# A change to a kernel

A Trainium2 kernel in raw Bass. Each change is traced through the code before it is run; then its result is given, and at the end why.

## The inputs

The reference program's inputs, by name, type and shape:

~~~text
x: float32 [6250, 128]
src: int32 [206250]
dst: int32 [206250]
edge_attr_48: float32 [206250, 48]
L0_gnn_w_self: float32 [128, 128]
L0_gnn_w_neigh: float32 [128, 128]
L0_gnn_b_neigh: float32 [128]
L1_gnn_Wl: float32 [128, 128]
L1_gnn_bl: float32 [128]
L1_gnn_Wr: float32 [128, 128]
L1_gnn_gn_weight: float32 [128]
L1_gnn_gn_bias: float32 [128]
L1_gnn_mean_scale: float32 [128]
L2_gnn_W: float32 [3, 128, 128]
L2_gnn_att_src: float32 [3, 4, 32]
L2_gnn_att_dst: float32 [3, 4, 32]
L2_gnn_bias: float32 [3, 128]
L3_gnn_u: float32 [64, 16]
L3_gnn_W1: float32 [288, 256]
L3_gnn_b1: float32 [256]
L3_gnn_W2: float32 [256, 128]
L3_gnn_b2: float32 [128]
~~~

## The kernel

This version passes the check below. Parts that the changes do not touch are left out, as marked.

~~~python
from collections import namedtuple
from contextlib import ExitStack
import concourse.bass as bass
from concourse import mybir
P = 128
D = 128
HEADS = 4
HC = D // HEADS
HW = HC + 1
AW = HEADS * HW
ROW = AW + HEADS
LAYERS = 3
# ... lines 13 to 15 left out
ROUND = 8
GROUP = 32
TG = 7
SD_W = 2 * P + 4
EPS = 1e-5
SLOPE = 0.2
PARTS = 3
LEAD = 8
BATCH = 4
# ... lines 25 to 31 left out
CELL_GROUP = 128 // SUB
# ... lines 33 to 39 left out
I32 = mybir.dt.int32
BF16 = mybir.dt.bfloat16
ALU = mybir.AluOpType
ACT = mybir.ActivationFunctionType
# ... lines 44 to 49 stand in the diff
    tiles = -(-nodes // (P * TG)) * TG
    chunks = -(-edges // P)
    slots = -(-(chunks + tiles - 1) // (2 * GROUP)) * 2 * GROUP
    blocks = slots // P if slots % P == 0 else slots // P + 1
# ... lines 54 to 56 left out
def build_graph_network(nc, g, a, out):
    NT, NS, NB, NR, NG = g.tiles, g.slots, g.blocks, g.rows, g.groups
    NTG = NT // TG
    KB = g.cell_blocks
    CG = KB * P // CELL_GROUP
    PER_BLOCK = P // CELL_GROUP
    CELLS = NT * SUB
    BW = CELLS * CELL_GROUP
    FREE = 1
    STEPS = GROUP // BATCH + 1
# ... lines 67 to 72 stand in the diff
    dst_rows = nc.dram_tensor("dst_rows", [NR + GROUP, P], BF16).ap()
    slot_masks = nc.dram_tensor("slot_masks", [3, NR + GROUP], F32).ap()
    segment_flags = nc.dram_tensor("segment_flags", [2, NR * P], BF16).ap()
    x_saved = nc.dram_tensor("x_saved", [NT * P, D], F32).ap()
    edge_stats = nc.dram_tensor("edge_stats", [NR * P, 2 * EA], F32).ap()
    with ExitStack() as ctx:
        def sb(name, shape, dt=F32):
            return ctx.enter_context(nc.sbuf_tensor(name, shape, dt))
        def sem(name):
            return ctx.enter_context(nc.semaphore(name))
        def sems(stage, names):
            return namedtuple(stage, names)(*[sem(f"{stage}_{n}") for n in names.split()])
        ctx.enter_context(nc.allow_non_contiguous_dma(reason="tables of indices, a few KB"))
# ... lines 86 to 92 stand in the diff
            taken[0] += size
            return arena[:, taken[0] - size:taken[0]]
        x_mem = sb("x_mem", [P, max(NT * D, P * KB + 2 * CELL_GROUP)])
        X = x_mem[:, 0:NT * D].rearrange("p (t d) -> p t d", d=D)
        H = carve(NT * ROW).rearrange("p (t w) -> p t w", w=ROW)
        acc = sb("acc", [P, NT * ROW])
        dst_local = sb("dst_local", [P, NR + 2 * GROUP])
        src_of = sb("src_of", [P, NR + 2 * GROUP])
        last_edge = sb("last_edge", [P, NR + 2 * GROUP], BF16)
# ... lines 102 to 108 stand in the diff
        node_stat = sb("node_stat", [P, 6, NT])
        degree, inv_degree, has_edge, no_edge_far, real_node, rows_before = (
            node_stat[:, k, :] for k in range(6))
        last_row = sb("last_row", [P, NT], I32)
# ... lines 113 to 119 left out
        acc_at = sb("acc_at", [1, CG + 4], I32)
# ... lines 121 to 127 left out
        w_att = sb("w_att", [D, LAYERS, D + 2 * HEADS])
        att_vec = sb("att_vec", [D, LAYERS, 2 * HEADS])
# ... lines 130 to 133 left out
        att_bias = sb("att_bias", [P, LAYERS, D])
# ... lines 135 to 137 left out
        WEIGHTS = 2 * LAYERS * HEADS + 18 + LAYERS
        GW = TG * D
        scratch_mem = carve(SCRATCH)
# ... lines 141 to 148 left out
        cat = over(6 * GW, P, TG, 3 * EA)
        ln_stats = sb("ln_stats", [P, TG, 6])
        ln_mean_var = sb("ln_mean_var", [P, TG, 2])
        ln_root = sb("ln_root", [P, 2, TG])
# ... lines 153 to 158 stand in the diff
        ea_sum = x_mem[0:2 * EA, 3 * SCAN:4 * SCAN]
        ea_flag = x_mem[0:2 * EA, 4 * SCAN:6 * SCAN].bitcast(BF16).rearrange("p (b m e) -> p b m e", b=2, m=2)
        ea_out = x_mem[:, 6 * SCAN:6 * SCAN + 4 * SCAN_CHUNKS * 2 * EA].rearrange(
            "p (b s c w) -> p b s c w", b=2, s=2, c=SCAN_CHUNKS)
        ea_now = bank[0:2 * EA, 0, 0:SCAN]
        half_of = sb("half_of", [2, 2 * EA], BF16)
        bound = sb("bound", [P, 2], I32)
# ... lines 166 to 183 left out
        big = gathered[:, :, :].rearrange("p a b -> p (a b)")
        at = 2 * NB * P
        sd_row = big[:, at:at + NB * SD_W].bitcast(I32).rearrange("p (k c) -> p k c", k=NB)
        dst_row = big[:, at + NB * SD_W:at + NB * (SD_W + P + 1)].rearrange("p (k c) -> p k c", k=NB)
        def part(n):
            return big[:, n * NB * P:(n + 1) * NB * P]
        src_now, edge_now, edge_before = (part(n).bitcast(I32).rearrange("p (k c) -> p k c", k=NB) for n in (2, 3, 4))
        edge_cmp = part(1).bitcast(I32).rearrange("p (k c) -> p k c", k=NB)
        sel = part(0)[:, 0:4 * P].rearrange("p (r q) -> p r q", r=4)
        pick_f = pick[:, :, :].rearrange("p a b -> p (a b)")
# ... lines 194 to 198 left out
        half = NB * (P + 1) + P
        dst_bf = scratch_mem[:, half:half + NB * P // 2].bitcast(BF16).rearrange("p (k c) -> p k c", k=NB)
        dst_tail = scratch_mem[0:GROUP, half + NB * P // 2:half + (NB + 1) * P // 2].bitcast(BF16)
        tile_cols = over(half + (NB + 1) * P // 2, P, NB, 33)
        w_turned = over(4 * GW, P, LAYERS, P)
        cell_now = [acc_f[:, n * NB * P:(n + 1) * NB * P].bitcast(I32).rearrange("p (k c) -> p k c", k=NB)
# ... lines 205 to 208 left out
        for home in (acc, dst_local, src_of):
            n = min(KB - first, (NT * ROW if home is acc else NR) // (2 * P))
# ... lines 211 to 221 left out
        Hp = carve(NT * PW // 2 + NT * PW % 2).bitcast(BF16)[:, 0:NT * PW].rearrange("p (t w) -> p t w", w=PW)
        cell_mem = [carve(BW // 2).bitcast(BF16) for _ in range(BUFS)]
        hot_src = carve(RING * P // 2).bitcast(BF16).rearrange("p (r e t) -> p r e t", e=P, t=PAIR)
        hot_cell = carve(RING * CELLS // 2).bitcast(BF16).rearrange("p (r e t) -> p r e t", e=CELLS, t=PAIR)
        place = carve(2 * P)
        folded = carve(D + 2)
        assert taken[0] <= ARENA
        masks_row = scratch_mem[0:1, 0:3 * (NR + GROUP)].rearrange("p (m n) -> p m n", m=3)
        line_a, line_b, line_c, line_d = (acc[0:1, n * NR:(n + 1) * NR] for n in range(4))
# ... lines 231 to 234 left out
        EARLY = GROUP * ROW // D
# ... lines 236 to 242 left out
        iota_nodes = sb("iota_nodes", [P, NT], I32)
# ... lines 244 to 248 left out
        win = over(4 * GW + LAYERS * P, P, 4, PER_BLOCK * KB).rearrange("p n (r k) -> p n r k", r=PER_BLOCK)
        chunk_idx = sb("chunk_idx", [P, SLOTS], I32)
        int_tmp = sb("int_tmp", [P, 2, NB], I32)
        win_i = over(4 * GW + LAYERS * P + 4 * PER_BLOCK * KB, P, PER_BLOCK * KB).bitcast(I32)
        sub_at = sb("sub_at", [P, 5])
        iota_i = over(GW, P, KEYS).bitcast(I32)
        quad = over(GW + 4 * P, P, P + 1)
        quad_i = over(GW + 6 * P - 16, P, P + 1).bitcast(I32)
        line_i = over(2 * GW + P, P, KEYS).bitcast(I32)
        iota_s = sb("iota_s", [P, 1 + KB], I32)
        acc_t = acc[:, :].rearrange("p (t w) -> p t w", w=ROW)
# ... lines 260 to 269 left out
        pre = sems("pre", "x_loaded weights_loaded tables_loaded zeroed iota merged kept prefixed spread cells_made "
                          "cells_stored dst_kept dst_stored indexed cells_gathered rows_gathered keyed turned_c copied_c "
# ... lines 272 to 274 left out
        d0 = sems("d0", "begun made cells kept moved0 moved1 moved2 moved3 summed folded joined added keyed")
        d1 = sems("d1", "summed folded joined added")
        tick = sem("pool_tick")
        pe_tick = sem("tensor_tick")
        dve_tick = sem("vector_tick")
        act_tick = sem("scalar_tick")
        table_stored = sem("table_stored")
# ... lines 282 to 284 left out
        n2 = sems("n2", "scaled turned copied product gelu joined gathered_sums colsum centred squares "
                        "summed colvar colroot norm_ready x_done")
        n3 = sems("n3", "scored weights weighed own_ready summed joined elu next turned copied hidden relu "
                        "product added stats_gathered stored")
        st = sems("stats", "x_kept loaded0 loaded1 placed scanned turned copied stored0 stored1 carried "
                           "carry_spread bound_loaded joined x_back")
# ... lines 291 to 296 stand in the diff
        UNITS = CELL_GROUP // UNIT
        BLOCKS_AT_ONCE = BUFS // PER_BLOCK
        assert CB * BUFS == CG and NT % (UNITS - 1) == 0
        SECOND = NT // (UNITS - 1)
# ... lines 301 to 303 left out
        RNG = GROUP // ROUND
        BACK_AT, SCALE_AT, ENDS_AT, CROSS_AT = 0, P, GROUP * PARTS * HEADS, GROUP * PARTS * HEADS + 2 * GROUP
        def region(k):
            return bank[:, 4 + k % (2 * BATCH) // 2, k % 2 * ROW:(k % 2 + 1) * ROW]
        SCANS = NR // (2 * SCAN_CHUNKS)
        SCANS_PER_GROUP = SCANS // (STATS_LAYERS * NG)
        assert SCANS_PER_GROUP * STATS_LAYERS * NG == SCANS and SCANS_PER_GROUP == 2
# ... lines 311 to 316 stand in the diff
                for step, by in steps:
                    if not isinstance(i, int) or 0 <= i + by < NTG:
                        step(i + by)
            ahead = max(by for _, by in steps)
# ... lines 321 to 328 left out
        def _(sp):
            sp.dma_start(edge_now, a["dst_line"][1:1 + NR * P].rearrange("(k q e) -> q k e", q=P, e=P)
# ... lines 331 to 335 left out
            sp.dma_start(edge_before, a["dst_line"][0:NR * P].rearrange("(k q e) -> q k e", q=P, e=P)
# ... lines 337 to 341 left out
            for n in range(LAYERS):
# ... lines 343 to 365 left out
            for n in range(LAYERS):
                sp.dma_start(att_bias[:, n, :], a["att_bias"][n, :].unsqueeze(0).to_broadcast([P, D])
                             ).then_inc(pre.weights_loaded, 16)
                weights += 1
            assert weights == WEIGHTS
# ... lines 371 to 376 stand in the diff
                             ).then_inc(pre.flags_stored, 16)
            sp.wait_ge(pre.changes, 1)
            sp.dma_start(change_rows.rearrange("(k q) e -> q k e", q=P), change
                         ).then_inc(pre.changes_stored, 16)
            sp.wait_ge(pre.dst_kept, 1)
            sp.dma_start(dst_rows[0:NR, :].rearrange("(k q) e -> q k e", q=P), dst_bf).then_inc(pre.dst_stored, 16)
            sp.dma_start(dst_rows[NR:NR + GROUP, :], dst_tail).then_inc(pre.dst_stored, 16)
# ... lines 384 to 391 left out
            def scan_loads(n, group, q):
                r = n * (NG * 2) + group * 2 + q
                sp.wait_ge(st.scanned, r - 1 + FREE)
                sp.dma_start(ea_in[:, q, :], a["edge_attr"][:, bass.ds(r * SCAN, SCAN)]).then_inc(st_loaded[q], 16)
                for half in range(2):
                    sp.dma_start(ea_flag[half * EA:(half + 1) * EA, q, :, :],
                                 segment_flags[:, bass.ds(half * EH + r * SCAN, SCAN)].unsqueeze(0)
# ... lines 399 to 410 left out
            with sp.Fori(0, CB - 1) as it:
                for f in range(BUFS):
                    sp.wait_ge(d1.summed, it * BUFS + f + 1)
                    sp.dma_start(cell_mem[f], cells_of(it * BUFS + f + BUFS)).then_inc(cells_moved[f], 16)
            with sp.Fori(0, NTG) as i:
                sp.wait_ge(tab.rows, 0 * NTG + i + 1 + FREE)
                sp.wait_ge(tab.parts, 0 * NTG + i + 1 + FREE)
# ... lines 418 to 424 stand in the diff
            def load_flags(slot, b):
                for view, col in ((start_flag, 0), (end_flag, 1)):
                    sp.dma_start(view[:, b, :].rearrange("s (h e) -> s h e", h=HEADS),
                                 change_rows[bass.ds(slot, GROUP), col:col + P].unsqueeze(1)
                                 .to_broadcast([GROUP, HEADS, P])).then_inc(att_flags[b], 16)
# ... lines 430 to 435 stand in the diff
            sp.wait_ge(pre.flags_stored, 32)
            for n in range(LAYERS):
                load_dst(0)
                for b in range(2):
                    load_flags(b * GROUP, b)
                if n < STATS_LAYERS:
                    for q in range(2):
# ... lines 443 to 455 stand in the diff
                if n < STATS_LAYERS:
                    for q in range(2):
                        scan_loads(n, NG - 1, q)
                if n < LAYERS - 1:
# ... lines 460 to 464 left out
            sp.wait_ge(att.summed, (LAYERS * NG + 1) * NBATCH)
            sp.dma_start(X_LAST[:, 0:EARLY, :], x_kept[:, 0:EARLY, :]).then_inc(st.x_back, 16)
            sp.wait_ge(att.summed, (LAYERS * NG + 2) * NBATCH)
# ... lines 468 to 474 left out
        def _(pool):
# ... lines 476 to 482 left out
            for k in range(KB):
                pool.indirect_dma_start(cell_row(k), None, edge_cells,
                                        bass.IndirectOffsetOnAxis(chunk_idx[:, k:k + 1], 0)
                                        ).then_inc(pre.cells_gathered, 16)
            pool.wait_ge(pre.edge_flags, 1)
            for k in range(NB):
                pool.indirect_dma_start(sd_row[:, k, :], None, a["chunks"],
                                        bass.IndirectOffsetOnAxis(chunk_idx[:, KB + k:KB + k + 1], 0)
                                        ).then_inc(pre.rows_gathered, 16)
            def own_rows(eng, n, i):
                eng.tensor_tensor(xc[:, :, :].rearrange("p t (h c) -> p t h c", h=HEADS),
                                  H[:, bass.ds(i * TG, TG), 0:AW].rearrange("p t (h c) -> p t h c",
# ... lines 495 to 506 left out
            def node_stats(i):
                for t in range(i * TG, (i + 1) * TG):
                    pool.indirect_dma_start(node_stats_in[:, t, :], None, edge_stats,
                                            bass.IndirectOffsetOnAxis(last_row[:, t:t + 1], 0)
# ... lines 511 to 536 left out
                pool.tensor_tensor(x_group, x_group, out_group, ALU.add).then_inc(n2.x_done, 1)
            for n in range(LAYERS):
                pool.wait_ge(table_stored, (n + 1) * 16 * NTG)
                if n == 0:
# ... lines 541 to 554 stand in the diff
                        pool.sem_inc(n3.summed, FREE)
                    pool.wait_ge(n3.weighed, n + 1)
                    if n == STATS_LAYERS - 1:
                        for i in range(NTG):
                            pool.wait_ge(n3.summed, n * NTG + i + FREE)
# ... lines 560 to 566 left out
                    else:
                        with pool.Fori(0, NTG) as i:
                            pool.wait_ge(n3.summed, n * NTG + i + FREE)
# ... lines 570 to 572 left out
        def _(act):
# ... lines 574 to 585 left out
            def scan_place(n, group, q):
                r = n * (NG * 2) + group * 2 + q
                act.wait_ge(st_loaded[q], 48 * (n * NG + 1) + group * 48)
# ... lines 589 to 596 left out
            def table_out(k, i):
                act.wait_ge(tab.product, k * NTG + i + 1)
                act.sem_inc(act_tick, 1)
                nc.scalar.copy(H[:, bass.ds(i * TG, TG), 0:AW].rearrange("p t (h c) -> p t h c",
# ... lines 601 to 620 left out
            nc.scalar.copy(dst_local[:, 0:NR], rows_a[:, 0:NR]).then_inc(pre.copied_a, 1)
            nc.scalar.copy(src_of[:, 0:NR], rows_b[:, 0:NR]).then_inc(pre.copied_a, 1)
# ... lines 623 to 635 left out
            def scan_copy(n, group, q, m):
                r = n * (NG * 2) + group * 2 + q
                act.wait_ge(st.turned, r * 2 + m + 1 + 2 * FREE)
                if m == 0:
                    act.wait_ge(st_stored[q], 32 * (n * NG + FREE) + group * 32)
# ... lines 641 to 643 left out
                if m == 1:
                    act.wait_ge(st.copied, r * 2 + 2 + 2 * FREE)
                    act.sem_inc(act_tick, 1)
                    for half in range(2):
                        act.dma_start(edge_stats.rearrange("(c e) w -> e c w", e=P)[
                            :, bass.ds(half * (NR // 2) + r * SCAN_CHUNKS, SCAN_CHUNKS), :],
                            ea_out[:, q, half, :, :]).then_inc(st_stored[q], 16)
# ... lines 651 to 664 left out
            act.sem_inc(n2.summed, FREE)
            with act.Fori(0, NTG) as i:
                act.wait_ge(n2.centred, i + 1)
                act.wait_ge(n2.summed, i + FREE)
# ... lines 669 to 679 left out
            def act_picks(where, slot):
                for k in range(ROUND):
                    nc.scalar.activation(pick_dist[:, k, :], col_index[:, :], ACT.Abs, scale=-1.0,
                                         bias=dst_local[:, bass.ds(slot + k, 1)])
                act.drain()
                nc.scalar.activation(pick[:, where:where + ROUND, :], pick_dist[:, :, :], ACT.Relu, scale=-1.0,
# ... lines 686 to 696 left out
            for n in range(LAYERS):
                for b in range(2):
                    nc.scalar.copy(staged_idx[:, b * GROUP:(b + 1) * GROUP],
                                   src_of[:, b * GROUP:(b + 1) * GROUP]).then_inc(att.staged, 1)
                if n == 0:
                    for stored in st_stored:
                        act.sem_inc(stored, 32 * FREE)
# ... lines 704 to 710 stand in the diff
                    act.wait_ge(att.shifted, head + 1)
                    nc.scalar.activation(prob, score[:, :, :], ACT.Exp).then_inc(att.prob, 1)
                    act.wait_ge(att.scale_rows, head + 1)
                    nc.scalar.activation(old_scale[:, :], bank[:, 3, SCALE_AT:SCALE_AT + HEADS], ACT.Exp
                                         ).then_inc(att.scale, 1)
                def act_group(it, b, head, ahead):
# ... lines 717 to 719 left out
                    for q in range(RNG):
# ... lines 721 to 726 left out
                        if head and q == 3:
                            act_exps(n * NG + g + 1, 1 - b)
                        if head:
                            act.wait_ge(att.summed, (n * NG + g + 2) * NBATCH + (q + 1) * (ROUND // BATCH))
                            act_picks(q * ROUND, it * (2 * GROUP) + (b + 1) * GROUP + q * ROUND)
                        if ahead and q < 2:
                            build_pick_t(n * NG + g + 3, q)
# ... lines 734 to 736 left out
                for part_no in range(2):
                    build_pick_t(n * NG + 1, part_no)
                for part_no in range(2):
                    build_pick_t(n * NG + 2, part_no)
                stage(0, 0, 0)
                act_exps(n * NG, 0)
                for it in range(PAIRS - 1):
                    for b in range(2):
                        act_group(it, b, True, True)
                act_group(PAIRS - 1, 0, True, False)
                act_group(PAIRS - 1, 1, False, False)
# ... lines 748 to 751 left out
                def exp_min(i):
                    act.wait_ge(n3.summed, n * NTG + i + 1 + FREE)
# ... lines 754 to 758 left out
                if n < LAYERS - 1:
# ... lines 760 to 782 left out
        def _(pe):
# ... lines 784 to 799 left out
            for n in range(LAYERS):
                pe.transpose(bank[:, n, 0:P], w_att[:, n, 0:D], ident[:, :]).then_inc(pre.w_made, 1)
            pe.wait_ge(pre.w_kept, 1)
            for n in range(LAYERS):
# ... lines 804 to 843 left out
            second_stage(BUFS - 1, 0, range(NT), 3 * D + 1).then_inc(d0.summed, 1)
# ... lines 845 to 847 left out
            with pe.Fori(0, CB) as it:
                for f in range(BUFS):
                    for u in range(UNITS):
# ... lines 851 to 863 left out
                        if u == UNITS - 1:
                            mm.then_inc(d0.summed, 1)
# ... lines 866 to 871 left out
            second_stage(BUFS - 1, 1, range(NT), 3 * D + 1).then_inc(d0.summed, 1)
# ... lines 873 to 890 left out
            def two_products(s, i, taken, w_own, w_mean, bias):
                pe.wait_ge(s.copied, 2 * i + 2)
                pe.wait_ge(taken, i + FREE)
                for t in range(TG):
                    pe.matmul(cols(4, t), tr_a[:, t, :], w_own, start=True, stop=False)
                    mm = pe.matmul(cols(4, t), tr_b[:, t, :], w_mean, start=False, stop=bias is None)
                    if bias is not None:
# ... lines 898 to 912 left out
            with pe.Fori(0, CB) as it:
                for f in range(BUFS):
# ... lines 915 to 920 left out
                    second_stage(f, f % 2, range(NT // 2, NT), 3 * D).then_inc(d1.summed, 1)
# ... lines 922 to 961 left out
            for n in range(LAYERS):
                def score_quarter(j, slot):
                    _, at = nc.values_load_multi_w_load_instructions(
                        offsets[32:33, bass.ds(slot + 4 * j, 4)], engines=[PE_E], min_val=0,
                        max_val=(NT - 1) * PARTS * HEADS, skip_runtime_bounds_check_because=BOUNDED)
                    for k in range(4 * j, 4 * j + 4):
                        mm = pe.matmul(bank[:, 2, k * PARTS * HEADS:(k + 1) * PARTS * HEADS], pick_t[:, k, :],
                                       dst_parts[:, bass.ds(at[k % 4], PARTS * HEADS)], start=True, stop=True)
                    if j == QG - 1:
                        mm.then_inc(att.dst_scored, 1)
                def scan_turn(n, group, q, m):
                    r = n * (NG * 2) + group * 2 + q
# ... lines 974 to 990 left out
                def turn_scores(head):
                    pe.wait_ge(att.scored, head + 1)
# ... lines 993 to 995 left out
                def turn_ends(head):
                    pe.wait_ge(att.firsts, head + 1)
# ... lines 998 to 1002 left out
                def turn_crossings(head):
                    pe.wait_ge(att.crossed, head + 1)
# ... lines 1005 to 1008 left out
                def turn_maxima(head):
                    pe.wait_ge(att.maxima, head + 1)
# ... lines 1011 to 1015 left out
                def spread_scale(head):
                    pe.wait_ge(att.picked, head * RNG + 1)
                    pe.wait_ge(att.used, head + 1)
                    pe.matmul(bank[:, 3, SCALE_AT:SCALE_AT + HEADS], pick[0:1, 0, :], log_scale[:, :],
                              start=True, stop=True).then_inc(att.scale_rows, 1)
                def score_some(first, last, slot, turned):
                    for j in range(first, last):
# ... lines 1023 to 1035 stand in the diff
                    g = it * 2 + b
# ... lines 1037 to 1043 stand in the diff
                            turn_ends(G + 1)
                        if head and m == 4:
                            turn_crossings(G + 1)
                        if head and m == 5:
                            turn_maxima(G + 1)
                        if n < STATS_LAYERS and m in (4, 5):
                            scan_turn(n, g, 0, m - 4)
                        if ahead and m == 5:
                            score_some(0, 2, slot, (G + 2) * 2)
                        if ahead and m == 6:
                            score_some(2, 5, slot, (G + 2) * 2)
                    if head:
                        spread_scale(G + 1)
                    if n < STATS_LAYERS:
                        scan_turn(n, g, 1, 0)
                    if ahead:
                        score_some(5, QG, slot, (G + 2) * 2)
                    if n < STATS_LAYERS:
                        scan_turn(n, g, 1, 1)
                score_some(0, QG, 0, n * NG * 2)
                turn_scores(n * NG)
                turn_ends(n * NG)
                turn_crossings(n * NG)
                turn_maxima(n * NG)
                score_some(0, QG, GROUP, (n * NG + 1) * 2)
                spread_scale(n * NG)
                for it in range(PAIRS - 1):
                    for b in range(2):
                        pe_group(it, b, True, True)
                pe_group(PAIRS - 1, 0, True, False)
                pe_group(PAIRS - 1, 1, False, False)
                if n < LAYERS - 1:
                    table_rows(n3.elu, n * NTG + FREE, n + 1, n + 1)
            pe.sem_inc(n3.added, FREE)
            with pe.Fori(0, NTG) as i:
# ... lines 1079 to 1093 left out
                half = TG * P // 2
                for m in range(2):
                    for c in range(2):
                        for part_no, (rows, tr) in enumerate(((P, tr_a), (2 * EA, tr_b), (EA, tr_c))):
                            mm = pe.matmul(bank[:, 6 * (1 - m) + c, 0:half],
                                           w1[0:rows, part_no, m * P:(m + 1) * P],
                                           tr[0:rows, :, :].rearrange("p t n -> p (t n)")[:, c * half:(c + 1) * half],
# ... lines 1101 to 1109 left out
        def _(dve):
# ... lines 1111 to 1213 left out
            dve.tensor_scalar(acc_at[:, 3:3 + CG].rearrange("p (k r) -> p r k", r=PER_BLOCK), win[0:1, 2, :, :], float(ROW), None,
# ... lines 1215 to 1256 left out
            dve.wait_ge(pre.w_made, LAYERS)
            dve.tensor_copy(w_turned[:, :, :], bank[:, 0:LAYERS, 0:P]).then_inc(pre.w_kept, 1)
            dve.wait_ge(pre.w_made, 2 * LAYERS + 2)
            dve.tensor_copy(w_att[:, :, D:D + 2 * HEADS], bank[:, 4:4 + LAYERS, 0:2 * HEADS])
# ... lines 1261 to 1263 left out
            dve.wait_ge(pre.rows_gathered, 16 * NB)
            dve.wait_ge(pre.cells_stored, 16)
            dve.tensor_copy(src_row, sd_row[:, :, 0:P])
            dve.tensor_copy(dst_row, sd_row[:, :, P:2 * P + 1])
# ... lines 1268 to 1285 left out
            dve.memset(dst_local[:, NR:], -1.0)
            dve.memset(src_of[:, NR:], 0.0)
            dve.memset(last_edge[:, NR:], 0.0)
            dve.memset(offsets[:, :], 0)
            then()
            dve.wait_ge(pre.turned, 4 * NB)
            dve.tensor_copy(last_edge[:, 0:NR], rows_a[:, 0:NR]).then_inc(pre.copied_b, 1)
            dve.tensor_scalar(offsets[0:1, 0:NR], rows_b[0:1, 0:NR], float(ROW), None, ALU.mult)
            dve.tensor_scalar(offsets[32:33, 0:NR], rows_b[32:33, 0:NR], float(PARTS * HEADS), None, ALU.mult
                              ).then_inc(pre.copied_b, 1)
            dve.wait_ge(pre.changes_stored, 16)
            dve.wait_ge(pre.dst_stored, 32)
            dve.wait_ge(pre.flags_stored, 32)
            then()
            dve.memset(acc[:, :], 0.0)
            dve.memset(cell_mem[BUFS - 1], 0.0)
            dve.memset(place[:, :], 0.0)
            dve.memset(folded[:, :], 0.0).then_inc(d0.begun, 1)
            then()
            def put_sum(group, joined, added, width):
                _, at = nc.values_load_multi_w_load_instructions(
                    acc_at[0:1, bass.ds(group, 1)], engines=[DVE_E], min_val=0, max_val=(NT - 2) * ROW,
                    skip_runtime_bounds_check_because=BOUNDED)
                dve.wait_ge(joined[0], joined[1])
                dve.wait_ge(added[0], added[1])
                rows = acc[:, bass.ds(at[0], 2 * ROW)].rearrange("p (t w) -> p t w", t=2)[:, :, 0:width]
                dve.tensor_tensor(rows, rows, bank[:, 6, :].rearrange("p (t w) -> p t w", t=2)[:, :, 0:width], ALU.add
                                  ).then_inc(added[0], 1)
            def fold(group, b, summed, width):
                dve.tensor_scalar(place[:, :], col256[:, :], rel_node[:, bass.ds(group, 1)], None, ALU.is_equal)
                dve.wait_ge(summed[0], summed[1])
# ... lines 1317 to 1324 left out
            with dve.Fori(0, CB) as it:
                for f in range(BUFS):
                    group = it * BUFS + f
                    block, at = f // PER_BLOCK, f % PER_BLOCK * CELL_GROUP
                    dve.tensor_copy(now[:, f % 2, :, :],
                                    key_lo[:, bass.ds(it * (2 * P * BLOCKS_AT_ONCE), 2 * P * BLOCKS_AT_ONCE)].rearrange(
                                        "p (k x s) -> p k x s", k=BLOCKS_AT_ONCE, x=2)[:, block, :, at:at + CELL_GROUP])
                    then()
                    for u in range(UNITS):
# ... lines 1334 to 1345 left out
                        if u == 4:
                            fold(group, f % 2, (d0.summed, group + 1), D + 1).then_inc(d0.folded, 1)
            then()
            dve.sem_inc(d0.keyed, 1)
            for k in range(3):
                put_sum(CG + k, (d0.joined, CG + 1 + k), (d0.added, CG + 1 + k), D + 1)
                if k < 2:
                    fold(CG + k, k, (d0.summed, CG + 1 + k), D + 1).then_inc(d0.folded, 1)
# ... lines 1354 to 1356 left out
            def scan_edges(n, group, q):
                r = n * (NG * 2) + group * 2 + q
# ... lines 1359 to 1440 left out
            dve.tensor_copy(line_c, rows_a[0:1, 0:NR])
            dve.tensor_copy(line_d, rows_b[0:1, 0:NR])
            then()
            dve.tensor_tensor(line_a[:, 1:NR], line_c[:, 1:NR], line_d[:, 0:NR - 1], ALU.is_equal)
            dve.tensor_tensor(line_b[:, 0:NR], line_c, line_d, ALU.is_equal)
            then()
            dve.tensor_tensor(line_c, line_a[:, 0:NR], line_b[:, 0:NR], ALU.mult)
            dve.tensor_tensor(line_d[:, 0:NR - 1], line_a[:, 1:NR], line_b[:, 0:NR - 1], ALU.mult)
            then()
            dve.tensor_scalar(masks_row[:, 0, 0:NR], line_a[:, 0:NR], 1.0, -FAR, ALU.subtract, ALU.mult)
            dve.tensor_scalar(masks_row[:, 1, 0:NR], line_c, 1.0, -FAR, ALU.subtract, ALU.mult)
            dve.tensor_scalar(masks_row[:, 2, 0:NR - 1], line_d[:, 0:NR - 1], 1.0, -FAR, ALU.subtract, ALU.mult
# ... lines 1453 to 1460 left out
            with dve.Fori(0, CB) as it:
                for f in range(BUFS):
                    group = it * BUFS + f
                    put_sum(group + 2, (d1.joined, group + 1), (d1.added, group + 1), D)
                    fold(group + 2, f % 2, (d1.summed, group + 1), D).then_inc(d1.folded, 1)
# ... lines 1466 to 1505 left out
            if NTG > 2:
                with dve.Fori(0, NTG - 2) as i:
                    centre(i + 1).then_inc(n2.centred, 1)
                    sum_squares(i).then_inc(n2.summed, 1)
# ... lines 1510 to 1513 left out
            for i in range(max(NTG - 2, 0), NTG):
                then()
                sums = sum_squares(i)
                sums.then_inc(n2.summed if i < NTG - 1 else n2.gathered_sums, 1)
# ... lines 1518 to 1525 left out
            def table_parts(k, i):
# ... lines 1527 to 1531 left out
                dve.tensor_copy(H[:, bass.ds(i * TG, TG), AW:ROW], scores[:, :, 0:HEADS])
                dve.tensor_copy(H[:, bass.ds(i * TG, TG), 0:AW].rearrange(
# ... lines 1534 to 1557 left out
            edp = bank[:, 2, 0:GROUP * PARTS * HEADS].rearrange("p (s m h) -> p h s m", m=PARTS, h=HEADS)
            back = bank[:, 3, BACK_AT:BACK_AT + P].rearrange("p (h s) -> p h s", h=HEADS)
            grp = bank[0:GROUP, 3, :]
            for n in range(LAYERS):
                if n:
# ... lines 1563 to 1579 stand in the diff
                                             ).then_inc(att.scored, 1)
                def first_scans(head, b, use):
                    dve.wait_ge(att_flags[b], 48 * (n * PAIRS + 1) + use * 48)
                    dve.wait_ge(att.score_rows, head + 1)
# ... lines 1584 to 1586 left out
                def carries(head, b):
                    dve.wait_ge(att.ends, head + 1)
# ... lines 1589 to 1598 left out
                def last_scans(head, b):
                    dve.wait_ge(att.cross_rows, head + 1)
# ... lines 1601 to 1605 left out
                    then()
                    dve.tensor_tensor(grp[:, P - 1::P], grp[:, P - 1::P], cross_rows[:, HEADS:2 * HEADS], ALU.max)
                    then()
                    dve.tensor_tensor_scan(grp, start_flag[:, b, :], grp, FAR, ALU.add, ALU.max)
# ... lines 1610 to 1623 stand in the diff
                    _, at = nc.values_load_multi_w_load_instructions(
                        offsets[0:1, bass.ds(slot, 1)], engines=[DVE_E], min_val=0, max_val=(NT - 1) * ROW,
                        skip_runtime_bounds_check_because=BOUNDED)
                    then()
                    dve.wait_ge(att.scale, G + 1)
                    first = acc[:, bass.ds(at[0], AW)].rearrange("p (h c) -> p h c", h=HEADS)
                    dve.tensor_tensor(first, first, old_scale[:, :].unsqueeze(2).to_broadcast([P, HEADS, HW]),
# ... lines 1631 to 1638 stand in the diff
                def add_batch(G, slot, m):
                    _, at = nc.values_load_multi_w_load_instructions(
                        offsets[0:1, bass.ds(slot + m * BATCH, BATCH)], engines=[DVE_E], min_val=0,
                        max_val=(NT - 1) * ROW, skip_runtime_bounds_check_because=BOUNDED)
                    dve.wait_ge(att.summed, (G + 2) * NBATCH + m + 1)
                    dve.sem_inc(dve_tick, 1)
                    for k in range(BATCH):
                        row = acc[:, bass.ds(at[k], ROW)]
                        then()
                        done = dve.tensor_tensor(row, row, region(m * BATCH + k), ALU.add)
                    done.then_inc(att.added, 1)
                def dve_group(it, b, head, ahead):
                    g = it * 2 + b
                    G = n * NG + g
# ... lines 1653 to 1663 stand in the diff
                        if head and m == 1:
                            first_scans(G + 1, 1 - b, use)
                        if head and m == 2:
                            carries(G + 1, 1 - b)
# ... lines 1668 to 1674 stand in the diff
                    join_streams()
                score_edges(n * NG, 0, 0)
                first_scans(n * NG, 0, 0)
                carries(n * NG, 0)
                last_scans(n * NG, 0)
                shift_scores(n * NG, 0, 0)
                for it in range(PAIRS - 1):
                    for b in range(2):
                        dve_group(it, b, True, True)
                dve_group(PAIRS - 1, 0, True, False)
                dve_group(PAIRS - 1, 1, False, False)
                then()
                dve.wait_ge(att.dst_scored, (n + 1) * NG)
                if n == STATS_LAYERS - 1:
                    keep_carry()
                def heads(v):
                    return v[:, :, 0:AW].rearrange("p t (h c) -> p t h c", h=HEADS)
                dve.tensor_tensor(att_w[:, 0, :, :], H[:, :, AW:ROW], score_t, ALU.add)
                dve.tensor_tensor(att_w[:, 2, :, :], acc_t[:, :, AW:ROW],
# ... lines 1694 to 1714 left out
                def weigh_sums(i):
# ... lines 1716 to 1718 left out
                    if n == LAYERS - 1:
# ... lines 1720 to 1732 left out
                    done.then_inc(n3.summed, 1)
# ... lines 1734 to 1738 left out
                if n < LAYERS - 1:
# ... lines 1740 to 1783 left out
def kernel(x, src, dst, edge_attr_48, L0_gnn_w_self, L0_gnn_w_neigh, L0_gnn_b_neigh, L1_gnn_Wl, L1_gnn_bl,
# ... lines 1785 to 1812 left out
    for name in _ARGS:
        v = np.ascontiguousarray(arrays[name])
        feeds[f"in_{name}"] = v
        aps[name] = nc.dram_tensor(f"in_{name}", v.shape, mybir.dt.from_np(v.dtype), kind="ExternalInput").ap()
    out = nc.dram_tensor("out_x", (g.tiles * P, D), F32, kind="ExternalOutput").ap()
# ... lines 1818 to 1820 left out
~~~

## The check

Each version is built for the chip and then run in the instruction-level simulator with its race detector on. The run must end, and the outputs must be finite and agree with the reference within bounds. A version can fail by a data race, a semaphore race, a deadlock, NaN or inf, wrong values, a read of memory that it has not written, or a refusal by the build. The simulator fills memory that was never written with NaN and refuses most reads of bytes that still belong to an earlier tile.

## Change 1, to the kernel above

~~~diff
--- before.py
+++ after.py
@@ -44,6 +44,7 @@
 AX = mybir.AxisListType
 DVE_E = mybir.EngineType.DVE
 PE_E = mybir.EngineType.PE
+SP_E = mybir.EngineType.SP
 BOUNDED = "tile indices are clamped to the last tile when the table is made"
 Geometry = namedtuple("Geometry", "nodes edges tiles chunks slots blocks rows groups cell_blocks")
 def geometry(nodes, edges):
@@ -67,6 +68,7 @@
     NBATCH = GROUP // BATCH
     FREE_REGIONS = 1 + FREE
     table = nc.dram_tensor("row_table", [NT * P, ROW], F32).ap()
+    slot_src = nc.dram_tensor("slot_src", [NR, P], I32).ap()
     edge_cells = nc.dram_tensor("edge_cells", [NR, 2 * P], F32).ap()
     cell_rows = nc.dram_tensor("cell_rows", [CG, P, BW], BF16).ap()
     change_rows = nc.dram_tensor("change_rows", [NR, P + 1], F32).ap()
@@ -86,7 +88,7 @@
         bank = ctx.enter_context(nc.psum_tensor("bank", [P, 8, 512], F32))
         SCRATCH = 6 * TG * D + 3 * TG * EA
         DENSE = NT * PW // 2 + 1 + BUFS * BW // 2 + RING * (P + CELLS) // 2 + 2 * P + D + 2
-        ARENA = max(NT * ROW + 2 * GROUP * ROW + GROUP * P + SCRATCH, DENSE)
+        ARENA = max(NT * ROW + (2 * GROUP + 1) * ROW + GROUP * P + SCRATCH, DENSE)
         arena = sb("arena", [P, ARENA])
         taken = [0]
         def carve(size):
@@ -102,7 +104,7 @@
         offsets = sb("offsets", [64, NR + 2 * GROUP], I32)
         dst_score = sb("dst_score", [P, NT * HEADS])
         dst_parts = sb("dst_parts", [P, NT * PARTS * HEADS], BF16)
-        gathered = carve(2 * GROUP * ROW).rearrange("p (k w) -> p k w", w=ROW)
+        gathered = carve((2 * GROUP + 1) * ROW).rearrange("p (k w) -> p k w", w=ROW)
         pick = carve(GROUP * P).rearrange("p (k e) -> p k e", e=P)
         staged_idx = sb("staged_idx", [P, 2 * GROUP], I32)
         pick_dist = sb("pick_dist", [P, ROUND, P], BF16)
@@ -153,6 +155,7 @@
         ln_coef = sb("ln_coef", [P, 2, TG])
         rest = sb("rest", [P, TG, HEADS])
         minus_one = sb("minus_one", [P, 1])
+        row_at = sb("row_at", [1, 2, P], I32)
         minus_part = sb("minus_part", [P, 1])
         ea_in = x_mem[0:2 * EA, 0:2 * SCAN].rearrange("p (b e) -> p b e", b=2)
         ea_max = x_mem[0:2 * EA, 2 * SCAN:3 * SCAN]
@@ -291,6 +294,8 @@
         att = sems("att", "staged picked rows_loaded turned dst_scored summed added flags0 flags1 "
                           "scored score_rows firsts ends crossed cross_rows maxima max_back shifted prob "
                           "log_scale scale_rows scale weighted used")
+        att_ordered = [[sem(f"att{n}_ordered{b}") for b in range(2)] for n in range(LAYERS)]
+        rows_told = sem("rows_told")
         att_gathered = [[sem(f"att{n}_gathered{b}") for b in range(2)] for n in range(LAYERS)]
         cells_moved = [d0.moved0, d0.moved1, d0.moved2, d0.moved3]
         CB = CG // BUFS
@@ -311,6 +316,14 @@
         EH = NR * P // 2
         PAIRS = NG // 2
         QG = GROUP // 4
+        def first_slot(g):
+            return GROUP + 1 if g % 2 else g // 2 % 2
+        def ordered_slot(g):
+            return None if g % 2 or g == 0 else (0, GROUP - 1)[g // 2 % 2]
+        def landed(g):
+            return sum(GROUP - (ordered_slot(k) is not None) for k in range(g % 2, g + 1, 2))
+        def ordered(g):
+            return P * sum(ordered_slot(k) is not None for k in range(g % 4, g + 1, 4))
         block = ctx.enter_context(nc.Block())
         def over_groups(eng, steps):
             def run(i):
@@ -371,6 +384,9 @@
             def store_rows(i):
                 sp.dma_start(table.rearrange("(t p) w -> p t w", p=P)[:, bass.ds(i * TG, TG), :],
                              H[:, bass.ds(i * TG, TG), :]).then_inc(table_stored, 16)
+            sp.wait_ge(pre.rows_gathered, 16 * NB)
+            sp.dma_start(slot_src.rearrange("(k q) e -> q k e", q=P), sd_row[:, :, 0:P]
+                         ).then_inc(pre.dst_stored, 16)
             sp.wait_ge(pre.edge_flags, 1)
             for m, flags in enumerate((flag_a, flag_b)):
                 sp.dma_start(segment_flags[m, :].rearrange("(k q e) -> q k e", q=P, e=P), flags
@@ -418,7 +434,7 @@
                 store_rows(i)
             sp.wait_ge(pre.changes_stored, 16)
             sp.wait_ge(pre.masks_stored, 16)
-            sp.wait_ge(pre.dst_stored, 32)
+            sp.wait_ge(pre.dst_stored, 48)
             def load_dst(slot):
                 sp.dma_start(pick_t, dst_rows[bass.ds(slot, GROUP), :].unsqueeze(0).to_broadcast([P, GROUP, P])
                              ).then_inc(att.rows_loaded, 16)
@@ -430,6 +446,22 @@
                 sp.dma_start(masks[:, b, :, :],
                              slot_masks[:, bass.ds(slot, GROUP + 1)].unsqueeze(0)
                              .to_broadcast([HEADS, 3, GROUP + 1])).then_inc(att_flags[b], 16)
+            def tell_rows(g):
+                slot = g * GROUP + ordered_slot(g)
+                sp.dma_start(row_at[:, g // 2 % 2, :], slot_src[slot:slot + 1, :]).then_inc(rows_told, 16)
+            def order_rows(n, g, half):
+                G, b = n * NG + g, g // 2 % 2
+                if half == 0:
+                    sp.wait_ge(rows_told, 16 * (n * (PAIRS - 1) + g // 2))
+                    sp.wait_ge(att.summed, (G - 4 + 2 + 1) * NBATCH)
+                at = first_slot(g) + ordered_slot(g)
+                for e in range(half * P // 2, (half + 1) * P // 2, 16):
+                    _, row = nc.values_load_multi_w_load_instructions(
+                        row_at[0:1, b, e:e + 16], engines=[SP_E], min_val=0, max_val=NT * P - 1,
+                        skip_runtime_bounds_check_because=BOUNDED)
+                    for k in range(16):
+                        sp.dma_start(gathered[e + k:e + k + 1, at, :], table[bass.ds(row[k], 1), :]
+                                     ).then_inc(att_ordered[n][b], 16)
             sp.wait_ge(ln.normed, 3 * NTG + FREE)
             sp.dma_start(x_saved.rearrange("(t p) d -> p t d", p=P), X[:, :, :]).then_inc(st.x_kept, 16)
             sp.wait_ge(st.x_kept, 16)
@@ -443,13 +475,22 @@
                         scan_loads(n, 0, q)
                 sp.wait_ge(att.dst_scored, n * NG + 1)
                 load_dst(GROUP)
+                tell_rows(2)
+                sp.wait_ge(table_stored, (n + 1) * 16 * NTG)
+                order_rows(n, 2, 0)
                 for it in range(PAIRS - 1):
+                    if it + 2 < PAIRS:
+                        tell_rows(2 * (it + 2))
                     for b in range(2):
                         slot = it * (2 * GROUP) + b * GROUP
                         sp.wait_ge(att.dst_scored, n * NG + it * 2 + b + 2)
                         load_dst(slot + 2 * GROUP)
                         sp.wait_ge(att.used, n * NG + it * 2 + b + 1)
                         load_flags(slot + 2 * GROUP, b)
+                        if b == 0:
+                            order_rows(n, 2 * (it + 1), 1)
+                        elif it + 2 < PAIRS:
+                            order_rows(n, 2 * (it + 2), 0)
                         if n < STATS_LAYERS:
                             for q in range(2):
                                 scan_loads(n, it * 2 + b + 1, q)
@@ -541,14 +582,17 @@
                     pool.sem_inc(att.summed, 2 * NBATCH)
                 for it in range(PAIRS):
                     for b in range(2):
+                        g = it * 2 + b
                         pool.wait_ge(att.staged, n * (NG + 1) + it * 2 + b + 1)
                         for q in range(RNG):
                             pool.wait_ge(att.summed, (n * NG + it * 2 + b) * NBATCH + (q + 1) * (ROUND // BATCH))
                             pool.sem_inc(tick, 1)
-                            for k in range(q * ROUND, (q + 1) * ROUND):
-                                at = b * GROUP + k
+                            for at in range(b * (GROUP + 1) + q * ROUND, b * (GROUP + 1) + (q + 1) * ROUND):
+                                k = at - first_slot(g)
+                                if k < 0 or k >= GROUP or k == ordered_slot(g):
+                                    continue
                                 pool.indirect_dma_start(gathered[:, at, :], None, table,
-                                                        bass.IndirectOffsetOnAxis(staged_idx[:, at:at + 1], 0)
+                                                        bass.IndirectOffsetOnAxis(staged_idx[:, b * GROUP + k:b * GROUP + k + 1], 0)
                                                         ).then_inc(att_gathered[n][b], 16)
                 if n < LAYERS - 1:
                     if n == 0:
@@ -704,7 +748,7 @@
                 for q in range(RNG):
                     act_picks(q * ROUND, q * ROUND)
                 def stage(b, use, slot):
-                    act.wait_ge(att_gathered[n][b], 16 * GROUP + use * (16 * GROUP))
+                    act.wait_ge(att_gathered[n][b], 16 * landed(2 * use + b))
                     nc.scalar.copy(staged_idx[:, b * GROUP:(b + 1) * GROUP],
                                    src_of[:, bass.ds(slot + 2 * GROUP, GROUP)]).then_inc(att.staged, 1)
                 def act_exps(head, b):
@@ -1023,13 +1067,13 @@
                         if j % (QG // 2) == 0:
                             pe.wait_ge(att.turned, turned + j // (QG // 2) + 1)
                         score_quarter(j, slot)
-                def sum_batch(G, b, m):
+                def sum_batch(G, g, m):
                     if m % (ROUND // BATCH) == 0:
                         pe.wait_ge(att.picked, G * RNG + m // (ROUND // BATCH) + 1)
                     pe.wait_ge(att.weighted, G * NBATCH + m + 1)
                     pe.wait_ge(att.added, G * STEPS + m + FREE + (1 if m >= 2 else 0))
                     for k in range(m * BATCH, (m + 1) * BATCH):
-                        mm = pe.matmul(region(k)[:, 0:ROW], pick[:, k, :], gathered[:, b * GROUP + k, :],
+                        mm = pe.matmul(region(k)[:, 0:ROW], pick[:, k, :], gathered[:, first_slot(g) + k, :],
                                        start=True, stop=True)
                     mm.then_inc(att.summed, 1)
                 def pe_group(it, b, head, ahead):
@@ -1037,7 +1081,7 @@
                     G = n * NG + g
                     slot = it * (2 * GROUP) + (b + 2) * GROUP
                     for m in range(NBATCH):
-                        sum_batch(G, b, m)
+                        sum_batch(G, g, m)
                         if head and m == 2:
                             turn_scores(G + 1)
                         if head and m == 3:
@@ -1563,17 +1607,19 @@
                     dve.memset(acc[:, :], 0.0)
                 dve.memset(carry_f[:, :], FAR)
                 dve.memset(carry_b[:, :], FAR)
-                def group_rows(b):
-                    return gathered[:, b * GROUP:(b + 1) * GROUP, :]
+                def group_rows(g):
+                    return gathered[:, first_slot(g):first_slot(g) + GROUP, :]
                 def score_edges(head, b, use):
                     dve.wait_ge(att.dst_scored, head + 1)
                     dve.sem_inc(dve_tick, 1)
                     dve.tensor_reduce(raw[:, :, :], edp, AX.X, ALU.add)
                     then()
-                    dve.wait_ge(att_gathered[n][b], 16 * GROUP + use * (16 * GROUP))
+                    dve.wait_ge(att_gathered[n][b], 16 * landed(2 * use + b))
+                    if ordered_slot(2 * use + b) is not None:
+                        dve.wait_ge(att_ordered[n][use % 2], 16 * ordered(2 * use + b))
                     dve.sem_inc(dve_tick, 1)
                     dve.tensor_tensor(raw[:, :, :], raw[:, :, :],
-                                      group_rows(b)[:, :, AW:ROW].rearrange("p s h -> p h s"), ALU.add)
+                                      group_rows(2 * use + b)[:, :, AW:ROW].rearrange("p s h -> p h s"), ALU.add)
                     then()
                     dve.scalar_tensor_tensor(out=score[:, :, :], in0=raw[:, :, :], scalar=SLOPE,
                                              in1=raw[:, :, :], op0=ALU.mult, op1=ALU.max
@@ -1610,14 +1656,14 @@
                     then()
                     dve.tensor_tensor_scan(seg_m[:, ::-1], end_flag[:, b, ::-1], grp[:, ::-1], FAR,
                                            ALU.add, ALU.max).then_inc(att.maxima, 1)
-                def shift_scores(head, b, slot):
+                def shift_scores(head, g, slot):
                     dve.wait_ge(att.max_back, head + 1)
                     dve.tensor_tensor(score[:, :, :], score[:, :, :], back, ALU.subtract
                                       ).then_inc(att.shifted, 1)
                     dve.tensor_tensor(log_scale[:, :], cross_rows[0:1, 0:HEADS],
                                       bank[0:1, 3, BACK_AT:BACK_AT + P:GROUP], ALU.subtract
                                       ).then_inc(att.log_scale, 1)
-                    dve.tensor_tensor(group_rows(b)[:, :, AW:ROW].rearrange("p s h -> p h s"), back,
+                    dve.tensor_tensor(group_rows(g)[:, :, AW:ROW].rearrange("p s h -> p h s"), back,
                                       last_edge[:, bass.ds(slot, GROUP)].unsqueeze(1)
                                       .to_broadcast([P, HEADS, GROUP]), ALU.mult).then_inc(att.used, 1)
                 def rescale(G, slot):
@@ -1631,8 +1677,8 @@
                                       ALU.mult).then_inc(att.added, 1)
                     dve.wait_ge(att.prob, G + 1)
                 tile_at = [None] * BATCH
-                def weigh(G, b, m):
-                    batch_rows = group_rows(b)[:, m * BATCH:(m + 1) * BATCH, 0:AW].rearrange("p s (h c) -> p s h c", h=HEADS)
+                def weigh(G, g, m):
+                    batch_rows = group_rows(g)[:, m * BATCH:(m + 1) * BATCH, 0:AW].rearrange("p s (h c) -> p s h c", h=HEADS)
                     dve.tensor_tensor(batch_rows, batch_rows,
                                       prob[:, :, m * BATCH:(m + 1) * BATCH].rearrange("p h s -> p s h").unsqueeze(3)
                                       .to_broadcast([P, BATCH, HEADS, HW]), ALU.mult).then_inc(att.weighted, 1)
@@ -1653,11 +1699,11 @@
                     slot = it * (2 * GROUP) + b * GROUP
                     use = it + b
                     rescale(G, slot)
-                    weigh(G, b, 0)
-                    weigh(G, b, 1)
+                    weigh(G, g, 0)
+                    weigh(G, g, 1)
                     for m in range(NBATCH):
                         if m + 2 < NBATCH:
-                            weigh(G, b, m + 2)
+                            weigh(G, g, m + 2)
                         add_batch(G, slot, m)
                         if head and m == 0:
                             score_edges(G + 1, 1 - b, use)
@@ -1668,7 +1714,7 @@
                         if head and m == 3:
                             last_scans(G + 1, 1 - b)
                         if head and m == 5:
-                            shift_scores(G + 1, 1 - b, slot + GROUP)
+                            shift_scores(G + 1, g + 1, slot + GROUP)
                         if n < STATS_LAYERS and m in (2, 6):
                             scan_edges(n, g, m // 4)
                 if n == STATS_LAYERS:
~~~

### Trace

1. Hunks in diff order.
 - `SP_E`: an engine name.
 - `slot_src`: DRAM, [NR, P] I32.
 - `ARENA` and `gathered`: 65 slots instead of 64.
 - `row_at`: SBUF, [1, 2, P] I32.
 - `att_ordered` (six semaphores) and `rows_told` (one).
 - `first_slot`, `ordered_slot`, `landed`, `ordered`: build-time index helpers.
 - SP prologue: a wait on `pre.rows_gathered`, then a store of `sd_row` to `slot_src` that increments `pre.dst_stored`.
 - SP wait on `pre.dst_stored`: 32 becomes 48.
 - `tell_rows`, `order_rows`, and their calls in the SP layer loop.
 - Pool gather loop: new slot arithmetic, one row skipped.
 - ACT `stage`: wait of `16 * landed(...)`.
 - PE `sum_batch`, DVE `group_rows`, `score_edges`, `shift_scores`, `weigh`: indexed by g rather than b.

2. Slot map. Odd groups start at 33 and hold 33..64. Group 0 holds 0..31, group 2 holds 1..32, group 4 holds 0..31, group 6 holds 1..32. The ordered row of g=2 is k=31, at slot 32. That of g=4 is k=0, at slot 0. That of g=6 is slot 32. Group 2 does not use slot 0 and group 0 does not use slot 32, so the prefetch target is outside the preceding even group. The largest slot is 64, which the 65-slot view holds.

3. Pool loop. For g=2 (first slot 1), q=0 visits at=0..7, so k=-1..6, and k=-1 is skipped. q=3 visits 24..31, so k=23..30. That is 31 gathers, and `landed(2)` = 32+31 = 63. For g=4, at=0 gives k=0, skipped as ordered: 31 more, 94 in total. For odd g, k runs 0..31, a full 32. The counts agree with `16 * landed(...)` in `stage` and `score_edges`.

4. Does Pool overwrite a row still being summed? Its wait is `(n * NG + it * 2 + b) * NBATCH + (q + 1) * (ROUND // BATCH)`. With the initial 16, that means group G-2 has summed k up to 8q+7. For g=4, q=0, Pool writes slots 1..7, which group 2 held as k=0..6. For g=2, q=0, it writes 1..7, held by group 0 as k=1..7. Both are covered.

5. Ordered writes. `order_rows` waits for `(G - 4 + 2 + 1) * NBATCH`. For n=0, g=4 that is 24, reached when group 0 has finished all eight batches (16+8). Slot 0 is then free. For g=2 at n=0 the wait is 8, met by Pool's initial 16, and SP has also waited for `table_stored` at 16*NTG. For a middle trip, g=6, group 2 has finished, so slot 32 is free, and sem [1] has had its wait for group 2 met before its second 2048 begins.

6. Ordered counts. Two halves of 64 DMAs of 16 give 2048 for g=2, and `ordered(2)` = 128 gives 2048. `ordered(4)` ranges over 0 and 4, where 0 has none: 128. `ordered(6)` = 256, 4096. In `dve_group`, it=0, b=1 calls `score_edges(G + 1, 0, 1)`, so 2*use+b = 2 and `use % 2` = 1, the index SP used. These match.

7. `rows_told`. `tell_rows(2)` precedes a wait for 16. `tell_rows(4)` comes at it=0, and `order_rows(n, 4, 0)` at b=1 waits for 32. Both are totals of everything issued. `tell_rows(6)` refills half 1 of `row_at` at it=1, after `order_rows(n, 2, 1)` loaded its registers at it=0. The last layer trip tells nothing when it+2 reaches PAIRS, and PAIRS-1 tells per layer match `n * (PAIRS - 1)`. This closes.

8. Can SP's new waits stall the ring? At it=0, b=1, SP waits for group 0's sums. Those need PE and DVE work whose rows, flags and scan loads were issued earlier. Group 1 does not need group 4's rows. No cycle shows. In the prologue SP now waits for `pre.rows_gathered` before it stores the flags. Pool's row gathers wait for `pre.edge_flags`, not for the flag store. The issuer of `pre.cells_stored` is left out, so nothing is concluded from it.

9. `pre.dst_stored`. Its increments are now three: `sp.dma_start(slot_src...` (16), `dst_rows[0:NR, :]` (16) and `dst_rows[NR:NR + GROUP, :]` (16). SP's own wait went to 48. DVE, before its dense stage, still has `dve.wait_ge(pre.dst_stored, 32)`, a line that stands in the kernel and in no hunk. Before the change 32 was the full total; now it is two thirds.

10. Does an order make the missing third harmless? If `slot_src` completes first, 32 is reached with `dst_rows` partly complete or with `dst_tail` outstanding. SP issues all three with no wait on `pre.dst_stored` between them; its waits there are `pre.edge_flags`, `pre.changes` and `pre.dst_kept`. The DMA page of the Trainium skill states that completion is not FIFO per issuing engine, and that DMAs sharing a semaphore can let a partial-total wait pass early. So different sets of increments can meet the 32.

11. Consequence. After that wait DVE runs `dve.memset(cell_mem[BUFS - 1], 0.0)`, `place` and `folded`, all carved from the arena that also holds `gathered` (hence `sd_row`) and `scratch_mem` (hence `dst_bf`, `dst_tail`). The wait existed to hold these writes behind the stores. A memory race may follow, but the exact overlap depends on a carve reset in left-out lines. The ambiguous wait does not depend on it.

12. Remaining places. The ordered load writes one partition and 136 fp32 from one table row, both contiguous; SP as issuer needs no cast or accumulation, and source and target are F32. `slot_src` and `sd_row` are both I32. `row_at` adds 1 KiB and the arena at most 544 bytes; the whole total cannot be formed. PE reads `first_slot(g) + k`, the same rows that DVE weighs.

13. Weighing. The slot rotation, gather counts, ordered counts and row table all hold. The fault is the DVE wait left at 32 on a semaphore that now collects 48 from three unordered DMAs. It stands in the prologue, before any ordered row is loaded, and exists on every schedule as an ambiguity. The forecast is a semaphore race at `dve.wait_ge(pre.dst_stored, 32)`, with a data race on the arena as the next candidate.

Verdict before the run: it fails with a semaphore race (chance of passing: 8 in 100).

### Result

The version failed with a semaphore race.

~~~text
SemaphoreRace: DVE (I-152809) waits for semaphore $112 pre_dst_stored >= 32, which can be met by SP (I-112) (incremented it to 32) and also by SP (I-113) (incremented it to 48): on hardware the wait may pass after either.
~~~

## Trying a fix

Steps 9 and 10 already found this fault. The message's `pre_dst_stored >= 32` is the DVE wait left at 32, and SP's increments to 32 (I-112) and 48 (I-113) are two of three DMA completions. The DVE wait needs the full 48.

~~~diff
--- before.py
+++ after.py
@@ -1339,5 +1339,5 @@
                               ).then_inc(pre.copied_b, 1)
             dve.wait_ge(pre.changes_stored, 16)
-            dve.wait_ge(pre.dst_stored, 32)
+            dve.wait_ge(pre.dst_stored, 48)
             dve.wait_ge(pre.flags_stored, 32)
             then()
~~~

At 48 the wait can be met only when all three stores have landed, so no subset of them satisfies it, and the arena writes stand behind all three. SP issues the `slot_src` store after `pre.rows_gathered`, for which DVE also waits earlier, so no cycle shows. The remaining risks are a left-out wait on the same semaphore, a left-out write over `sd_row` before its new store ends, and a hidden fault in the ordered row loads. Passing is more likely than not. Chance of passing: 75 in 100.

The patched version passed the check.

The run confirms that the patched version passes the check with DVE's wait at 48; it was not run on a chip. The patch cures the fault, since the full total leaves no choice among the three stores. It keeps the whole change. SP's own wait already stood at 48, and no other printed line needs mending.

## Why change 1 failed

A wait below the total of several unordered DMAs on one semaphore does not say which of them have landed. The message shows this for the count of 32. In the passing kernel the same wait was sound, because 32 was everything the semaphore ever collected.

On a chip the wait could pass with one store, or parts of several, still outstanding: the Trainium skill's DMA page says completion is not FIFO per issuing engine and that a partial total over DMAs sharing a semaphore does not show which bytes landed. The memsets that follow write arena memory, from which `gathered` and the scratch sources are carved, but the lines fixing the dense carves' start are left out. Damaged data is therefore plausible, not shown (not run).

The trace in hindsight. The forecast was right. Step 9 decided it, and step 10 supplied the rule that makes the order open.

Step 2's "The largest slot is 64, which the 65-slot view holds" recounts correctly: 33 + 31 = 64. Step 12's numbers also recount correctly: HW = 33, AW = 4 × 33 = 132 and ROW = 132 + 4 = 136 fp32, which is 544 bytes, and "at most 544 bytes" holds as a bound whichever arm of `max` wins.

Steps 8 and 11 met left-out lines and said so. The patched version passed with the slot rotation, the gather counts and the ordered loads unchanged, which agrees with step 13's weighing of them. The overlap in step 11 stays open.

To carry over. When a change adds a DMA that increments an existing semaphore, find every wait on that semaphore on every engine. A wait may keep its old count where the new increment is ordered after that wait, or after the increments that the wait counts. Otherwise raise the count to include the new DMA, or give the new DMA a semaphore of its own.
